# A change to a kernel

A Trainium2 kernel in raw Bass. Each change is traced through the code before it is run; then its result is given, and at the end why.

## The inputs

From the reference program:

~~~python
kernel_name = 'mk_metaformer_d1_conv_nchw384_r2_755444'
~~~

The reference program's inputs, by name, type and shape:

~~~text
x: float32 [16, 192, 32, 32]
L0_conv_weight: float32 [192, 1, 7, 7]
L0_ffn_W1: float32 [768, 192]
L0_ffn_b1: float32 [768]
L0_ffn_W2: float32 [192, 768]
L0_ffn_b2: float32 [192]
~~~

## The kernel

This version passes the check below.

~~~python
import concourse.bass as bass
from concourse import mybir
from contextlib import ExitStack
F32 = mybir.dt.float32
F16 = mybir.dt.float16
ALU = mybir.AluOpType
ACT = mybir.ActivationFunctionType
AX = mybir.AxisListType
P = 128
B, C, H, W = 16, 192, 32, 32
PIX = H * W
HID = 4 * C
KS, PAD = 7, 3
GROUPS = 5
C1 = C - P
HALF = PIX // 2
QTR = HALF // 2
RB = 4
NB = H // RB
NN = B * NB
PAIRS = B // 2
SG = 16
NSG = C // SG
BLK = NN * SG
CG = 4
NCG = C // CG
UW = 64
NQ = 3 * RB
WW = CG * NQ * W
KW = CG // 2 * KS * W
KP = 8
XSC = 16.0
QB, QEPS = 128.0, 1e-5
CLIP = 127.99999237060547
MT = HID // P
RP1 = HID // GROUPS // 3
RP2 = C // GROUPS
FT = (B // GROUPS * GROUPS) * 2
GT = FT // GROUPS
OW = HALF + QTR
WTN = (3 * HID + MT * C) // 2
PREP = 14
ARENA = 52480
YR, Y2R = 9, 8
YC = 3
KEPT = 4
LAGA = GT
LAGH = LAGA + 1
LAG2 = LAGH + 1
LAGE = LAG2 + 1
LAGF = LAGE + GT
VBLK = {k: (0, 1, 2, 3, 8, 9, 10) if k < PAIRS - 2 else tuple(range(9)) for k in range(PAIRS)}
BATCH = ((0, 2), (2, 6), (6, 10), (10, 15))
BSTEP = (-2, -1, 0, 1)
FREED = {3: 2, 4: 3, 5: 3, 6: 4, 7: 4, 8: 4}
PNORM = range(1, 8)
THIRD, FOURTH = 5, 26
BUFS = [(0, 1, 0, 1, 0, 2)[u] if u <= THIRD else (1, 0, 2)[u % 3] if u < FOURTH else (3, 2, 1, 0)[(u - FOURTH) % 4]
        for u in range(NCG)]
ROOM = {THIRD: 3, FOURTH: 23}
HA, HL, LP = 2, 4, 3
LAST = FT - LAGH
ORDER = {False: (*range(HA, MT), *range(HA)), True: (*range(LP, MT), *range(LP))}
def build(nc, x, cw, w1, b1, w2, b2, out):
    ctx = ExitStack()
    with ctx:
        arena = ctx.enter_context(nc.sbuf_tensor("arena", [P, ARENA], F32))
        def view(at, words, dt=F32):
            v = arena[:, at:at + words]
            return v if dt == F32 else v.bitcast(dt)
        def sb(name, shape, dt=F32):
            return ctx.enter_context(nc.sbuf_tensor(name, shape, dt))
        def sem(name):
            return ctx.enter_context(nc.semaphore(name))
        kz_d = nc.dram_tensor("kz_d", (NCG, W, CG * KS * W), F32).ap()
        park_d = nc.dram_tensor("park_d", (2 * (B - KEPT), P, RB * C), F32).ap()
        X1 = view(0, NN * C).rearrange("p (n c) -> p n c", n=NN)
        XB = NN * C
        XN = view(XB, C * NN).rearrange("p (c n) -> p c n", c=C)
        R = XB + C * NN
        PW = 3 * PIX
        nat = [view(at, PW).rearrange("p (s n) -> p s n", s=3) for at in (XB - 2 * NB * C, R)]
        KX = view(2 * 2 * NB * C, W * KW)[0:2 * NCG].rearrange("p (w s a u) -> p w s a u", w=W, s=CG // 2, a=KS)
        spare = XB + WW + WTN + GROUPS * (3 * C + HID)
        wb_at = [R, R + WW, XB, spare]
        assert WW <= NN * CG * ROOM[THIRD] and spare + WW <= XB + NN * CG * ROOM[FOURTH]
        WF = [view(at, WW) for at in wb_at]
        WB = [w.rearrange("p (c d m) -> p d c m", d=3, c=CG) for w in WF]
        at = XB + WW
        WT = view(at, WTN)
        W1A, W1M, W1Q = [WT[:, i * HID // 2:(i + 1) * HID // 2].bitcast(F16) for i in range(3)]
        W2T = WT[:, 3 * HID // 2:WTN].bitcast(F16).rearrange("p (m c) -> p m c", m=MT)
        at += WTN
        w1w = view(at, GROUPS * 3 * C).rearrange("p (g n) -> p g n", g=GROUPS)
        at += GROUPS * 3 * C
        w2w = view(at, GROUPS * HID).rearrange("p (g n) -> p g n", g=GROUPS)
        assert at + GROUPS * HID <= XB + 6 * BLK
        w1s = [w1w[:, g, 0:3 * C // 2].bitcast(F16).rearrange("p (r c) -> p r c", r=3) for g in range(GROUPS)]
        w2s = [w2w[:, g, 0:HID // 2].bitcast(F16).rearrange("p (m f) -> p m f", m=MT) for g in range(GROUPS)]
        TT = view(XB, 2 * 3 * HALF // 2, F16).rearrange("p (r k n) -> p r k n", r=2, k=3)
        assert 3 * HALF <= WW
        at = XB + WW + WTN
        TN = view(at, 2 * RB * C).rearrange("p (r j c) -> p r j c", r=2, j=RB)
        at += 2 * RB * C
        Y2 = view(at, Y2R * OW).rearrange("p (r n) -> p r n", r=Y2R)
        ST2 = view(at, 5 * NB * 6).rearrange("p (n k) -> p n k", n=5 * NB)
        DF2 = view(at + 5 * NB * 6, 5 * NB)
        at += Y2R * OW
        XL = [view(at + i * C * RB, C * RB).rearrange("p (n c) -> p n c", n=RB) for i in range(3)]
        at += 3 * C * RB
        XF = [view(at + i * C * RB, C * RB).rearrange("p (n c) -> p n c", n=RB) for i in range(2)]
        at += 2 * C * RB
        HI = view(at, MT * HALF, F16).rearrange("p (r m n) -> p r m n", r=2, m=MT)
        SA = view(at, NN * 6).rearrange("p (n k) -> p n k", n=NN)
        assert at + NN * 6 <= XB + 8 * BLK and at >= XB + 4 * BLK
        at += MT * HALF
        YB = at
        at = ARENA - P - P // 2
        assert YB + YC * MT * HALF <= at and R + PW <= at and R + 2 * WW <= at
        ones, ident = view(at, P), view(at + P, P // 2, F16)
        KK = 2 * KS * KS
        kraw, kacc = [view(7 * 2 * NB * C - (2 - k) * KK, KK)[0:2 * NCG].rearrange("p (s a b) -> p s a b", s=CG // 2, a=KS)
                      for k in range(2)]
        identf = sb("identf", [P, P])
        b1s = sb("b1s", [P, MT])
        b2s = sb("b2s", [P, 2])
        eps = sb("eps", [P, 2])
        ST = sb("ST", [P, 2 * NB, 6])
        DF = sb("DF", [P, 2 * NB])
        SM = sb("SM", [P, NN])
        VR = sb("VR", [P, NN])
        wsum = sb("wsum", [P, 2 * GROUPS])
        wmean = sb("wmean", [P, 2 * GROUPS])
        am = sb("am", [P, GT])
        am2 = sb("am2", [P, GT])
        gm = sb("gm", [P, 10])
        gs = sb("gs", [P, 2])
        bank = [ctx.enter_context(nc.psum_tensor(f"bank{i}", [P, 512], F32)) for i in range(8)]
        cps = bank[0:4]
        t1a = bank[4][:, 0:480].bitcast(F16)
        t1b = bank[5][:, 0:480].bitcast(F16)
        t2 = [bank[2 + m // 3][:, (m % 3) * 96:(m % 3) * 96 + 95].bitcast(F16).rearrange("p (g q) -> p g q", g=GROUPS)
              for m in range(MT)]
        m1p = bank[0:2]
        m2a, m2b = bank[2], bank[3]
        tA, tB = bank[4], bank[5]
        xA, xB = bank[6], bank[7]
        row = xB[0:1, QTR:QTR + P]
        top = [xB[:, QTR + P + k:QTR + P + k + 1] for k in range(2)]
        consts = sem("consts"); zeroed = sem("zeroed"); ld_k = sem("ld_k"); ker_step = sem("ker_step")
        st_ker = [sem(f"st_ker{i}") for i in range(W // KP)]
        ld_x = [sem(f"ld_x{i}") for i in range(2)]
        tr1 = sem("tr1"); ev_x = sem("ev_x")
        bn = sem("bn"); mom = sem("mom"); bnA = sem("bnA"); mixA = sem("mixA"); mix = sem("mix"); vsum = sem("vsum"); var = sem("var")
        sd = sem("sd"); rs = sem("rs"); nm = sem("nm")
        xnA = sem("xnA"); xnV = sem("xnV"); blank = sem("blank")
        ld_wb = [sem(f"ld_wb{i}") for i in range(4)]
        conv = sem("conv"); cev = sem("cev")
        ld_w = sem("ld_w"); ld_b = sem("ld_b"); bias_step = sem("bias_step")
        prep_sum = sem("prep_sum"); prep_tot = sem("prep_tot"); prep_mean = sem("prep_mean")
        prep_sign = sem("prep_sign"); prep_t = sem("prep_t"); prep_done = sem("prep_done")
        st_pk = [sem(f"st_pk{k}") for k in range(PAIRS)]; ld_l = [sem(f"ld_l{i}") for i in range(3)]; ld_f = [sem(f"ld_f{i}") for i in range(2)]
        tnv = sem("tnv"); trP = sem("trP"); trQ = sem("trQ"); thi = sem("thi"); tlo = sem("tlo")
        mm1 = sem("mm1"); ev1 = sem("ev1"); amx = sem("amx")
        gmx = sem("gmx"); gall = sem("gall"); gsc_t = sem("gsc_t"); gsc = sem("gsc")
        gelu = sem("gelu"); hiA = sem("hiA"); hiV = sem("hiV"); lo2 = sem("lo2"); lo2v = sem("lo2v")
        mm2 = [sem("mm2a"), sem("mm2b")]; ev2 = sem("ev2"); amx2 = sem("amx2")
        gmx2 = sem("gmx2"); gtr = [sem(f"gtr{i}") for i in range(2)]; gone = [sem(f"gone{i}") for i in range(2)]; gall2 = sem("gall2"); gsc2_t = sem("gsc2_t"); gsc2 = sem("gsc2")
        xps = sem("xps"); xpl = sem("xpl"); ld_g = [sem(f"ld_g{i}") for i in range(GT - 1)]; fin = sem("fin"); f15 = sem("f15")
        st_o = [sem(f"st_o{i}") for i in range(Y2R)]; st_f15 = sem("st_f15")
        block = ctx.enter_context(nc.Block())
        def x1half(h, parked):
            return X1[:, RB * h:RB * h + RB, :] if parked is None or h < 2 * KEPT else parked
        def yslot(u):
            r = u % YR
            at = YB + r * MT * HALF if r < YC else KEPT * NB * C + (r - YC) * MT * HALF
            return view(at, MT * HALF).rearrange("p (g n) -> p g n", n=QTR)
        def low_half(u, m0, m1):
            y = yslot(u)[:, 2 * m0:2 * m1, :].bitcast(F16)
            return y.rearrange("p g (n e) -> p g n e", e=2)[:, :, :, 0]
        def hib(u, m0, m1):
            return HI[:, u % 2, m0:m1, :].rearrange("p m (h n) -> p (m h) n", n=QTR)
        def ha(u):
            return HL if u >= LAST else HA
        def lows(u):
            return 2 * (u + 1) if u < LAST else 2 * LAST + u + 1 - LAST
        early = list(range(FT - GT + 1, FT))
        at = XB + WW + WTN
        XE = [*XL, *(view(at + i * RB * C, RB * C).rearrange("p (n c) -> p n c", n=RB) for i in range(2))]
        turned = {v: pair for v, pair in zip(early, ((bank[0], bank[1]), (tA, tB), (m2a, m2b), (xA, xB), (bank[0], bank[1])))}
        def turn(u):
            return turned.get(u, (xA, xB))
        def conv_out_parts(g):
            return X1[:, :, g * CG:(g + 1) * CG], cps[g % 4][:, :].rearrange("p (c n) -> p n c", c=CG)
        def uses(u):
            return BUFS[:u + 1].count(BUFS[u])
        def user_before(u):
            return max((k for k in range(u) if BUFS[k] == BUFS[u]), default=-1)
        def mean1(k):
            return SM[:, 2 * NB * (k % 3):2 * NB * (k % 3 + 1)]
        def var1(k):
            return VR[:, 2 * NB * (k % 3):2 * NB * (k % 3 + 1)]
        KER_STEPS = 8 + W + 1
        def unit_pieces(k):
            return [i for i in range(W // KP) if i * KP * KW < (k - 1) * 2 * NB * C and (i + 1) * KP * KW > (k - 2) * 2 * NB * C]
        def batch_of(i):
            return next(k for k, (a, z) in enumerate(BATCH) if a <= i < z)
        def taken(i):
            return batch_of(i) + 1
        def load_bands(q, u, rows):
            q.wait_ge(blank, 1 if u < THIRD else 2 if u < FOURTH else 3)
            if user_before(u) >= 0:
                q.wait_ge(conv, user_before(u) + 1)
            for r in rows:
                dst = WF[BUFS[u]][r * W:(r + 1) * W].rearrange("p (c q) -> p c q", c=CG)
                q.dma_start(dst[:, :, (r + 1) * W:(r + 1 + KS) * W], kz_d[u].rearrange("w (c q) -> w c q", c=CG)) \
                    .then_inc(ld_wb[BUFS[u]], 16)
        def store_upper(q, u, slot, done):
            for e in range(2):
                at = u % 2 * HALF + e * QTR
                q.dma_start(out[u // 2, P:C, at:at + QTR], Y2[e * C1:(e + 1) * C1, slot, HALF:OW]).then_inc(done, 16)
        @block.sync
        def _(sp):
            for h in range(2):
                sp.dma_start(kraw[h * NCG:(h + 1) * NCG], cw.rearrange("(g h s) o a b -> h g (s o) a b", h=2, s=CG // 2)[h]) \
                    .then_inc(ld_k, 16)
            def load_x(k):
                t = nat[k % 2]
                sp.dma_start(t[:, 0:2, :], x[2 * k:2 * k + 2, 0:P, :].rearrange("b c n -> c b n")).then_inc(ld_x[k % 2], 16)
                for e in range(2):
                    sp.dma_start(t[e * C1:(e + 1) * C1, 2, :], x[2 * k + e, P:C, :]).then_inc(ld_x[k % 2], 16)
            load_x(0)
            load_x(1)
            for k in range(2, PAIRS):
                i = k - 2
                if i < W // KP:
                    sp.wait_ge(ker_step, 8 + KP * (i + 1))
                    for h in range(2):
                        sp.dma_start(kz_d[:, KP * i:KP * (i + 1), h * KW:(h + 1) * KW],
                                     KX[h * NCG:(h + 1) * NCG, KP * i:KP * (i + 1)].rearrange("p w s a u -> p w (s a u)")) \
                            .then_inc(st_ker[i], 16)
                sp.wait_ge(tr1, NB * (k - 1))
                load_x(k)
            for done in st_ker:
                sp.wait_ge(done, 32)
            for u in range(NCG):
                load_bands(sp, u, range(RB) if u < 2 else range(RB // 2))
            sp.wait_ge(cev, NCG)
            for k in range(KEPT // 2, PAIRS):
                a = 4 * (k - KEPT // 2)
                sp.dma_start(park_d[a:a + 4].rearrange("h p m -> p h m"), X1[:, 2 * NB * k:2 * NB * (k + 1), :]
                             .rearrange("p (h n) c -> p h (n c)", h=4)).then_inc(st_pk[k], 16)
            def bring_on(h):
                sp.dma_start(XL[h % 3].rearrange("p n c -> p (n c)"), park_d[h - 2 * KEPT]).then_inc(ld_l[h % 3], 16)
            def bring_back(h):
                sp.dma_start(XF[h % 2].rearrange("p n c -> p (n c)"), park_d[h - 2 * KEPT]).then_inc(ld_f[h % 2], 16)
            def store(u, slot, done):
                b, half = u // 2, u % 2
                sp.dma_start(out[b, 0:P, half * HALF:(half + 1) * HALF], Y2[:, slot, 0:HALF]).then_inc(done, 16)
                if u not in early:
                    store_upper(sp, u, slot, done)
            for h in range(2):
                sp.wait_ge(f15, 2 * (h + 1))
                store(FT + h, Y2R - 2 + h, st_f15)
            sp.wait_ge(st_pk[KEPT // 2], 16)
            for h in range(2 * KEPT, 2 * KEPT + 3):
                bring_on(h)
            bring_back(2 * KEPT)
            bring_back(2 * KEPT + 1)
            for k in range(KEPT // 2 + 1, PAIRS):
                sp.wait_ge(st_pk[k], 16)
            for s in range(FT + LAGF + 2):
                h = s + 1
                if 2 * KEPT + 3 <= h < FT:
                    sp.wait_ge(tnv, h - 2)
                    bring_on(h)
                u = s - LAGF - 1
                if 0 <= u < FT:
                    sp.wait_ge(fin, u + 1)
                    store(u, u % Y2R, st_o[u % Y2R])
                    if 2 * KEPT <= u < early[0] - 2:
                        bring_back(u + 2)
                if s == FT:
                    sp.wait_ge(tnv, FT)
                    for i, h in enumerate(early):
                        if i == 3:
                            sp.wait_ge(trQ, FT)
                        sp.dma_start(XE[i].rearrange("p n c -> p (n c)"), park_d[h - 2 * KEPT]).then_inc(ld_g[i], 16)
            for r in range(Y2R):
                sp.wait_ge(st_o[r], 48 * len(range(r, FT, Y2R)))
            sp.wait_ge(st_f15, 96)
        @block.gpsimd
        def _(pool):
            def diagonal(m):
                pool.affine_select(out=m, in_=m, compare_op=ALU.not_equal, fill=1.0, base=0,
                                   pattern=[[-1, P]], channel_multiplier=1).then_inc(consts, 1)
            pool.memset(identf[:, :], 0.0).then_inc(consts, 1)
            pool.wait_ge(consts, 1)
            diagonal(identf[:, :])
            pool.memset(eps[:, 0:1], 1e-6).then_inc(consts, 1)
            pool.memset(eps[:, 1:2], 1e-5 / (XSC * XSC)).then_inc(consts, 1)
            pool.memset(KX[:, W // 2:], 0.0).then_inc(zeroed, 1)
            pool.memset(ident, 0.0).then_inc(consts, 1)
            pool.wait_ge(consts, 5)
            diagonal(ident)
            pool.memset(ones, 1.0).then_inc(consts, 1)
            pool.wait_ge(tr1, NB * PAIRS)
            for i in range(6):
                last = pool.memset(view(R + i * WW // 3, WW // 3), 0.0)
            last.then_inc(blank, 1)
            pool.wait_ge(conv, ROOM[THIRD])
            pool.memset(WF[2], 0.0).then_inc(blank, 1)
            pool.wait_ge(conv, ROOM[FOURTH])
            pool.memset(WF[3], 0.0).then_inc(blank, 1)
            pool.wait_ge(conv, ROOM[FOURTH] + 1)
            for q in range(GROUPS):
                pool.dma_start(w1w[0:RP1, q, :], w1[q * 3 * RP1:(q + 1) * 3 * RP1, :]
                               .rearrange("(p r) c -> p (r c)", r=3)).then_inc(ld_w, 16)
                pool.dma_start(w2w[0:RP2, q, :], w2[q * RP2:(q + 1) * RP2, :]).then_inc(ld_w, 16)
            for m in (W1A, W1M, W1Q):
                pool.memset(m[:, GROUPS * 3 * RP1:], 0.0).then_inc(prep_done, 1)
            pool.memset(W2T[:, :, GROUPS * RP2:], 0.0).then_inc(prep_done, 1)
            def normal(h):
                pool.wait_ge(nm, PAIRS + taken(h // 2))
                if h == PNORM[0]:
                    pool.wait_ge(tnv, h)
                if h >= 2:
                    pool.wait_ge(trQ, h - 1)
                for jj in range(RB):
                    n = RB * h + jj
                    last = pool.tensor_scalar(TN[:, h % 2, jj, :], X1[:, n, :], VR[:, n:n + 1], SM[:, n:n + 1], ALU.mult, ALU.add)
                last.then_inc(tnv, 1)
            for h in PNORM:
                normal(h)
            def low(u, m0, m1):
                for m in range(m0, m1):
                    last = pool.tensor_tensor(out=low_half(u, m, m + 1), in0=yslot(u)[:, 2 * m:2 * m + 2, :],
                                              in1=hib(u, m, m + 1), op=ALU.subtract)
                last.then_inc(lo2, 1)
            for u in range(LAST):
                pool.wait_ge(hiV, u + 1)
                low(u, HA, MT)
                pool.wait_ge(hiA, u + 1)
                low(u, 0, HA)
            for u in range(LAST, FT):
                pool.wait_ge(hiA, u + 1)
                low(u, 0, LP)
        @block.scalar
        def _(act):
            act.dma_start(b1s[:, :], b1.rearrange("(m p) -> p m", p=P), allow_slow_non_contiguous=True).then_inc(ld_b, 16)
            act.dma_start(b2s[:, 0:1], b2[0:P].rearrange("(p o) -> p o", o=1)).then_inc(ld_b, 16)
            for e in range(2):
                act.dma_start(b2s[e * C1:(e + 1) * C1, 1:2], b2[P:C].rearrange("(p o) -> p o", o=1)).then_inc(ld_b, 16)
            act.wait_ge(consts, 4)
            def bring(k):
                for j in range(NB):
                    t = NB * k + j
                    act.wait_ge(tr1, t + 1)
                    if j == 0:
                        for i in unit_pieces(k):
                            act.wait_ge(st_ker[i], 32)
                    if t == NB * 6:
                        act.wait_ge(ker_step, KER_STEPS)
                    if t == NB * (PAIRS - 1):
                        act.wait_ge(tr1, NB * (PAIRS - 1))
                    n = 2 * NB * k + j
                    act.activation(X1[:, n:n + NB + 1:NB, :], bank[t % 8][:, 0:2 * C].rearrange("p (b c) -> p b c", b=2),
                                   ACT.Copy).then_inc(ev_x, 1)
            def deviation(k):
                act.wait_ge(var, k + 1)
                v = var1(k)
                act.activation(v, v, ACT.Sqrt, bias=eps[:, 0:1], scale=1.0 / C).then_inc(sd, 1)
            def normal1(k):
                act.wait_ge(nm, k + 1)
                for n in range(2 * NB):
                    if n not in VBLK[k]:
                        b = 2 * NB * k + n
                        last = act.activation(XN[:, :, b], X1[:, b, :], ACT.Identity, bias=mean1(k)[:, n:n + 1],
                                              scale=var1(k)[:, n:n + 1])
                last.then_inc(xnA, 1)
            for k in range(PAIRS + 1):
                if k == PAIRS - 1:
                    bring(k)
                if k:
                    deviation(k - 1)
                if k < PAIRS - 1:
                    bring(k)
                if k:
                    normal1(k - 1)
            def sign(dst, src, mean):
                act.activation(dst, src, ACT.Sign, bias=mean, scale=1.0).then_inc(prep_sign, 1)
            def signs(i):
                if i < GROUPS:
                    sign(w1s[i][0:RP1], w1w[0:RP1, i, :].rearrange("p (r c) -> p r c", r=3), wmean[0:RP1, i:i + 1])
                else:
                    q = i - GROUPS
                    sign(w2s[q][0:RP2], w2w[0:RP2, q, :].rearrange("p (m f) -> p m f", m=MT),
                         wmean[0:RP2, GROUPS + q:GROUPS + q + 1])
            for done in st_ker:
                act.wait_ge(done, 32)
            for g in range(2, NCG):
                load_bands(act, g, range(RB // 2, RB))
                if g >= 38:
                    act.wait_ge(prep_mean, 2)
                    signs(g - 38)
            n = GROUPS * 3 * RP1
            act.wait_ge(prep_t, 1)
            for dst, src, ch in ((W1A, t1a, slice(0, P)), (W1Q, t1b, slice(0, P)), (W1M, t1a, slice(0, C1)),
                                 (W1M, t1b, slice(C1, P))):
                o = dst[ch, 0:n].rearrange("p (g q r) -> p g r q", g=GROUPS, r=3)
                i = src[ch, :].rearrange("p (g r q) -> p g r q", g=GROUPS, r=3)[:, :, :, 0:RP1]
                act.activation(o, i, ACT.Copy).then_inc(prep_done, 1)
            def second_weights():
                act.wait_ge(prep_t, 2)
                for m in range(MT):
                    act.activation(W2T[:, m, 0:GROUPS * RP2].rearrange("p (g q) -> p g q", g=GROUPS), t2[m], ACT.Copy) \
                        .then_inc(prep_done, 1)
            def x_alone(h):
                act.wait_ge(xps, h + 1)
                act.activation(Y2[:, Y2R - 2 + h, 0:HALF], xA[:, :], ACT.Copy).then_inc(f15, 1)
                act.activation(Y2[:, Y2R - 2 + h, HALF:OW], xB[:, 0:QTR], ACT.Copy).then_inc(f15, 1)
            def deviation2(k):
                a, z = BATCH[k]
                cols = slice(a * NB, z * NB)
                act.wait_ge(var, PAIRS + k + 1)
                act.activation(VR[:, cols], VR[:, cols], ACT.Sqrt, bias=eps[:, 1:2],
                               scale=1.0 / (C * XSC * XSC)).then_inc(sd, 1)
            def token_high(h):
                if h >= 2:
                    act.wait_ge(mm1, MT * (h - 1))
                act.wait_ge(trP, h + 1)
                act.activation(TT[:, h % 2, 0, :], tA[:, :], ACT.Copy).then_inc(thi, 1)
                act.wait_ge(trQ, h + 1)
                act.activation(TT[:, h % 2, 1, :], tB[:, :], ACT.Copy).then_inc(thi, 1)
            def hidden(s, m):
                c = s * MT + m
                act.wait_ge(mm1, c + 1)
                if m == 0:
                    if s >= YR:
                        act.wait_ge(mm2[1], s - YR + 1)
                    elif s >= YC:
                        act.wait_ge(st_pk[KEPT // 2 + s - YC], 16)
                        act.wait_ge(f15, 4)
                        act.wait_ge(var, PAIRS + FREED[s])
                act.activation(yslot(s)[:, 2 * m:2 * m + 2, :], m1p[c % 2][:, :].rearrange("p (h n) -> p h n", h=2),
                               ACT.Identity, bias=b1s[:, m:m + 1], scale=1.0).then_inc(ev1, 1)
            def gelus(u, part):
                act.wait_ge(gsc, u // GT + 1)
                y = yslot(u)[:, 4 * part:4 * part + 4, :]
                act.activation(y, y, ACT.Gelu, scale=gm[:, 5:6]).then_inc(gelu, 1)
            def high(u, m0, m1):
                act.wait_ge(gelu, 3 * (u + 1))
                if u >= 2:
                    act.wait_ge(mm2[1], u - 1)
                last = act.activation(hib(u, m0, m1), yslot(u)[:, 2 * m0:2 * m1, :], ACT.Copy)
                if m1 == ha(u):
                    last.then_inc(hiA, 1)
            def result(u, part):
                if part == 0:
                    if u >= Y2R:
                        act.wait_ge(st_o[u % Y2R], 48 * (u // Y2R))
                    elif u >= Y2R - 2:
                        act.wait_ge(st_f15, 48 * (u - Y2R + 3))
                    act.wait_ge(mm2[0], u + 1)
                    act.activation(Y2[:, u % Y2R, 0:HALF], m2a[:, :], ACT.Identity, bias=b2s[:, 0:1], scale=1.0).then_inc(ev2, 1)
                else:
                    act.wait_ge(mm2[1], u + 1)
                    act.activation(Y2[:, u % Y2R, HALF:OW], m2b[:, 0:QTR], ACT.Identity, bias=b2s[:, 1:2], scale=1.0) \
                        .then_inc(ev2, 1)
            for s in range(-2, FT + LAGF):
                if s == -2:
                    second_weights()
                    deviation2(0)
                    x_alone(0)
                    x_alone(1)
                u, k, w, first = s - LAGA, s - LAGH, s - LAGE, s % GT == 0
                if s > FT and 0 <= w < FT:
                    result(w, 0)
                for m in range(MT):
                    if 0 <= s < FT:
                        hidden(s, m)
                    if m < 2 and 0 <= k < FT and 2 * m < ha(k):
                        high(k, 2 * m, 2 * m + 2)
                    if m == 0 and 0 <= w < FT:
                        result(w, 1)
                    if m == MT - 1 and 0 <= s - LAG2 and s < FT:
                        result(s - LAG2, 0)
                    if m == 2 and 0 <= s + 1 < FT:
                        token_high(s + 1)
                    if m >= 3 and 0 <= u < FT and not first:
                        gelus(u, m - 3)
                    for b in range(1, len(BATCH)):
                        if BSTEP[b] + 1 == s and m == 3:
                            deviation2(b)
                if 0 <= u < FT and first:
                    for part in range(3):
                        gelus(u, part)
            for u in early:
                act.wait_ge(fin, u + 1)
                store_upper(act, u, u % Y2R, st_o[u % Y2R])
        @block.vector
        def _(dve):
            v = nc.vector
            dve.wait_ge(ld_k, 32)
            rev = slice(None, None, -1)
            def rot(s, k):
                w = kraw[:, s, :, :]
                if k == 1:
                    return w[:, :, rev].rearrange("p a b -> p b a")
                if k == 2:
                    return w[:, rev, rev]
                return w[:, rev, :].rearrange("p a b -> p b a")
            n = 0
            for k in (1, 2, 3):
                for s in range(2):
                    v.tensor_tensor(out=kacc[:, s, :, :], in0=(kraw if k == 1 else kacc)[:, s, :, :], in1=rot(s, k),
                                    op=ALU.add).then_inc(ker_step, 1)
                n += 2
                dve.wait_ge(ker_step, n)
            v.tensor_scalar(kacc, kacc, 0.25, None, ALU.mult).then_inc(ker_step, 1)
            v.memset(KX[:, 0:W // 2], 0.0).then_inc(ker_step, 1)
            dve.wait_ge(ker_step, 8)
            for w in range(W):
                if w == W // 2:
                    dve.wait_ge(zeroed, 1)
                u0, u1 = max(0, w - PAD), min(W, w + PAD + 1)
                cols = kacc[:, :, rev, w + PAD + 1 - u1:w + PAD + 1 - u0]
                v.tensor_copy(KX[:, w, :, :, u0:u1], cols[:, :, :, rev]).then_inc(ker_step, 1)
            v.memset(wsum[:, :], 0.0).then_inc(ker_step, 1)
            MIX = 9
            def have(kk):
                k = max(0, kk - PAIRS)
                return min(kk, PAIRS) * 2 * NB + sum(q - p for p, q in BATCH[:k]) * NB
            def merge(kk, st, df, sm, vr):
                dve.wait_ge(bn, have(kk + 1))
                v.tensor_tensor(out=df, in0=st[:, :, 1], in1=st[:, :, 4], op=ALU.subtract).then_inc(mom, 1)
                v.tensor_tensor(out=sm, in0=st[:, :, 1], in1=st[:, :, 4], op=ALU.add).then_inc(mom, 1)
                v.tensor_tensor(out=vr, in0=st[:, :, 2], in1=st[:, :, 5], op=ALU.add).then_inc(mom, 1)
                dve.wait_ge(mom, 4 * kk + 3)
                v.tensor_tensor(out=df, in0=df, in1=df, op=ALU.mult).then_inc(mom, 1)
                dve.wait_ge(mom, 4 * kk + 4)
                v.scalar_tensor_tensor(out=vr, in0=df, scalar=float(C // 4), in1=vr, op0=ALU.mult, op1=ALU.add).then_inc(vsum, 1)
                v.tensor_scalar(sm, sm, -0.5, None, ALU.mult).then_inc(var, 1)
            def stats1(k):
                if k >= 3:
                    dve.wait_ge(xnA, k - 2)
                    dve.wait_ge(xnV, k - 2)
                for j in range(NB):
                    if k == PAIRS - 1 and j == NB // 2:
                        factors1(k - 1)
                    dve.wait_ge(ev_x, NB * k + j + 1)
                    for n in (j, j + NB):
                        v.bn_stats(ST[:, n, :], X1[:, 2 * NB * k + n, :]).then_inc(bn, 1)
                merge(k, ST[:, 0:2 * NB, :], DF[:, 0:2 * NB], mean1(k), var1(k))
            def factors1(k):
                mul, add = var1(k), mean1(k)
                dve.wait_ge(sd, k + 1)
                v.reciprocal(mul, mul).then_inc(rs, 1)
                dve.wait_ge(rs, k + 1)
                v.tensor_tensor(out=add, in0=add, in1=mul, op=ALU.mult).then_inc(nm, 1)
            def normal1(k):
                mul, add = var1(k), mean1(k)
                dve.wait_ge(nm, k + 1)
                for n in VBLK[k]:
                    b = 2 * NB * k + n
                    last = v.tensor_scalar(XN[:, :, b], X1[:, b, :], mul[:, n:n + 1], add[:, n:n + 1], ALU.mult, ALU.add)
                last.then_inc(xnV, 1)
            for k in range(PAIRS + 1):
                if 0 < k < PAIRS - 1:
                    factors1(k - 1)
                    normal1(k - 1)
                if k < PAIRS:
                    stats1(k)
                if k == PAIRS - 1:
                    normal1(k - 1)
                if k == PAIRS:
                    factors1(k - 1)
                    normal1(k - 1)
            def weight_sums(q):
                dve.wait_ge(ld_w, 32 * GROUPS)
                v.reduce_sum(wsum[0:RP1, q:q + 1], w1w[0:RP1, q, :], axis=AX.X).then_inc(prep_sum, 1)
                v.reduce_sum(wsum[0:RP2, GROUPS + q:GROUPS + q + 1], w2w[0:RP2, q, :], axis=AX.X).then_inc(prep_sum, 1)
            def weight_means():
                dve.wait_ge(prep_tot, 1)
                v.tensor_scalar(wmean[:, 0:GROUPS], bank[4][:, 0:GROUPS], -1.0 / (3 * RP1 * C), None, ALU.mult) \
                    .then_inc(prep_mean, 1)
                v.tensor_scalar(wmean[:, GROUPS:], bank[4][:, GROUPS:2 * GROUPS], -1.0 / (RP2 * HID), None, ALU.mult) \
                    .then_inc(prep_mean, 1)
                dve.wait_ge(ld_b, 64)
                v.tensor_scalar(b1s[:, :], b1s[:, :], XSC, None, ALU.mult).then_inc(bias_step, 1)
            def lower_statistics(a, z):
                for n in range(a, z):
                    v.bn_stats(SA[:, n, :], X1[:, n, 0:P]).then_inc(bnA, 1)
            def lower_whole():
                dve.wait_ge(bnA, NN)
                v.tensor_tensor(out=SA[:, :, 0], in0=SA[:, :, 1], in1=SA[:, :, 4], op=ALU.add).then_inc(mixA, 1)
                v.tensor_tensor(out=SA[:, :, 3], in0=SA[:, :, 1], in1=SA[:, :, 4], op=ALU.subtract).then_inc(mixA, 1)
                v.tensor_tensor(out=SA[:, :, 2], in0=SA[:, :, 2], in1=SA[:, :, 5], op=ALU.add).then_inc(mixA, 1)
                dve.wait_ge(mixA, 2)
                v.tensor_tensor(out=SA[:, :, 3], in0=SA[:, :, 3], in1=SA[:, :, 3], op=ALU.mult).then_inc(mixA, 1)
                dve.wait_ge(mixA, 4)
                v.scalar_tensor_tensor(out=SA[:, :, 2], in0=SA[:, :, 3], scalar=float(P // 4), in1=SA[:, :, 2], op0=ALU.mult,
                                       op1=ALU.add).then_inc(mixA, 1)
            PARTS = 14
            for g in range(NCG):
                dve.wait_ge(conv, g + 1)
                dst, src = conv_out_parts(g)
                v.tensor_tensor(out=dst, in0=src, in1=dst, op=ALU.add).then_inc(cev, 1)
                if g == 32:
                    dve.wait_ge(cev, P // CG)
                if 32 <= g < 32 + PARTS:
                    lower_statistics((g - 32) * NN // PARTS, (g - 31) * NN // PARTS)
                if 28 <= g < 28 + GROUPS:
                    weight_sums(g - 28)
                if g == 35:
                    weight_means()
                if g == 32 + PARTS:
                    lower_whole()
            def statistics(k):
                a, z = BATCH[k]
                for n in range(a * NB, z * NB):
                    v.bn_stats(ST2[:, n - a * NB, :], X1[:, n, P:C]).then_inc(bn, 1)
                n0, n1, m = a * NB, z * NB, (z - a) * NB
                sa, sb_, sm, vr, df = SA[:, n0:n1, :], ST2[:, 0:m, :], SM[:, n0:n1], VR[:, n0:n1], DF2[:, 0:m]
                at = MIX * k
                if k == 0:
                    dve.wait_ge(mixA, 5)
                dve.wait_ge(bn, have(PAIRS + k + 1))
                v.tensor_tensor(out=sb_[:, :, 0], in0=sb_[:, :, 1], in1=sb_[:, :, 4], op=ALU.add).then_inc(mix, 1)
                v.tensor_tensor(out=sb_[:, :, 3], in0=sb_[:, :, 1], in1=sb_[:, :, 4], op=ALU.subtract).then_inc(mix, 1)
                v.tensor_tensor(out=df, in0=sb_[:, :, 2], in1=sb_[:, :, 5], op=ALU.add).then_inc(mix, 1)
                dve.wait_ge(mix, at + 2)
                v.tensor_tensor(out=sb_[:, :, 3], in0=sb_[:, :, 3], in1=sb_[:, :, 3], op=ALU.mult).then_inc(mix, 1)
                v.tensor_tensor(out=sa[:, :, 1], in0=sa[:, :, 0], in1=sb_[:, :, 0], op=ALU.subtract).then_inc(mix, 1)
                v.scalar_tensor_tensor(out=sm, in0=sa[:, :, 0], scalar=2.0, in1=sb_[:, :, 0], op0=ALU.mult,
                                       op1=ALU.add).then_inc(mix, 1)
                dve.wait_ge(mix, at + 4)
                v.scalar_tensor_tensor(out=df, in0=sb_[:, :, 3], scalar=float(C1 // 4), in1=df, op0=ALU.mult,
                                       op1=ALU.add).then_inc(mix, 1)
                dve.wait_ge(mix, at + 5)
                v.tensor_tensor(out=sa[:, :, 1], in0=sa[:, :, 1], in1=sa[:, :, 1], op=ALU.mult).then_inc(mix, 1)
                dve.wait_ge(mix, at + 7)
                v.tensor_tensor(out=vr, in0=sa[:, :, 2], in1=df, op=ALU.add).then_inc(mix, 1)
                dve.wait_ge(mix, at + 9)
                v.scalar_tensor_tensor(out=vr, in0=sa[:, :, 1], scalar=P * C1 / (4 * C), in1=vr, op0=ALU.mult,
                                       op1=ALU.add).then_inc(var, 1)
            def scales(k):
                a, z = BATCH[k]
                cols = slice(a * NB, z * NB)
                dve.wait_ge(sd, PAIRS + k + 1)
                v.reciprocal(VR[:, cols], VR[:, cols]).then_inc(rs, 1)
                dve.wait_ge(rs, PAIRS + k + 1)
                v.scalar_tensor_tensor(out=SM[:, cols], in0=SM[:, cols], scalar=-1.0 / 6.0, in1=VR[:, cols], op0=ALU.mult,
                                       op1=ALU.mult).then_inc(nm, 1)
            def normal(h):
                i, half = h // 2, h % 2
                dve.wait_ge(nm, PAIRS + taken(i))
                if i >= KEPT:
                    dve.wait_ge(ld_l[h % 3], 16 * ((h - 2 * KEPT) // 3 + 1))
                if h >= 2:
                    dve.wait_ge(trQ, h - 1)
                if h and h - 1 in PNORM:
                    dve.wait_ge(tnv, h)
                x1 = x1half(h, XL[h % 3])
                for jj in range(RB):
                    n = RB * h + jj
                    last = v.tensor_scalar(TN[:, h % 2, jj, :], x1[:, jj, :], VR[:, n:n + 1], SM[:, n:n + 1], ALU.mult, ALU.add)
                last.then_inc(tnv, 1)
            def token_low(h):
                t = TT[:, h % 2, :, :]
                dve.wait_ge(thi, 2 * h + 2)
                v.tensor_tensor(out=t[:, 2, :], in0=tB[:, :], in1=t[:, 1, :], op=ALU.subtract).then_inc(tlo, 1)
                dve.wait_ge(tlo, 2 * h + 1)
                v.tensor_tensor(out=t[0:C1, 1, :], in0=tA[0:C1, :], in1=t[0:C1, 0, :], op=ALU.subtract).then_inc(tlo, 1)
            def high(u):
                dve.wait_ge(gelu, 3 * (u + 1))
                if u >= 2:
                    dve.wait_ge(mm2[1], u - 1)
                v.tensor_copy(hib(u, ha(u), MT), yslot(u)[:, 2 * ha(u):2 * MT, :]).then_inc(hiV, 1)
                if u >= LAST:
                    dve.wait_ge(hiV, u + 1)
                    low(u, HL, MT)
                    dve.wait_ge(hiA, u + 1)
                    low(u, LP, HL)
            def low(u, m0, m1):
                v.tensor_tensor(out=low_half(u, m0, m1), in0=yslot(u)[:, 2 * m0:2 * m1, :], in1=hib(u, m0, m1),
                                op=ALU.subtract).then_inc(lo2v, 1)
            def largest(u):
                dve.wait_ge(ev1, MT * (u + 1))
                v.tensor_reduce(am[:, u % GT:u % GT + 1], yslot(u), AX.XY, ALU.max, apply_absolute_value=True).then_inc(amx, 1)
                if u % GT == GT - 1:
                    dve.wait_ge(amx, u + 1)
                    v.tensor_reduce(gm[:, 0:1], am[:, :], AX.X, ALU.max).then_inc(gmx, 1)
            def over_row(k, g):
                dve.wait_ge(gtr[k], g)
                v.tensor_reduce(gs[0:1, k:k + 1], row, AX.X, ALU.max).then_inc(gone[k], 1)
            def scale(g):
                dve.wait_ge(gall, g)
                v.tensor_scalar(gm[:, 2:3], top[0], 1.0 / XSC, QEPS, ALU.mult, ALU.add).then_inc(gsc_t, 1)
                v.reciprocal(gm[:, 3:4], top[0]).then_inc(gsc_t, 1)
                dve.wait_ge(gsc_t, 4 * g - 2)
                v.reciprocal(gm[:, 2:3], gm[:, 2:3]).then_inc(gsc_t, 1)
                dve.wait_ge(gsc_t, 4 * g - 1)
                v.tensor_scalar(gm[:, 4:5], gm[:, 2:3], QB / XSC, None, ALU.mult).then_inc(gsc_t, 1)
                dve.wait_ge(gsc_t, 4 * g)
                if g >= 2:
                    dve.wait_ge(gelu, 3 * GT * (g - 1))
                v.tensor_scalar(gm[:, 5:6], gm[:, 3:4], CLIP, gm[:, 4:5], ALU.mult, ALU.min).then_inc(gsc, 1)
            def largest2(u):
                dve.wait_ge(ev2, 2 * (u + 1))
                v.tensor_reduce(am2[:, u % GT:u % GT + 1], Y2[:, u % Y2R, :], AX.X, ALU.max,
                                apply_absolute_value=True).then_inc(amx2, 1)
                if u % GT == GT - 1:
                    dve.wait_ge(amx2, u + 1)
                    v.tensor_reduce(gm[:, 6:7], am2[:, :], AX.X, ALU.max).then_inc(gmx2, 1)
            def scale2(g):
                dve.wait_ge(gall2, g)
                v.tensor_scalar(gm[:, 8:9], top[1], QEPS, None, ALU.add).then_inc(gsc2_t, 1)
                v.reciprocal(gm[:, 7:8], top[1]).then_inc(gsc2_t, 1)
                dve.wait_ge(gsc2_t, 4 * g - 3)
                v.reciprocal(gm[:, 8:9], gm[:, 8:9]).then_inc(gsc2_t, 1)
                dve.wait_ge(gsc2_t, 4 * g - 1)
                v.tensor_scalar(gm[:, 8:9], gm[:, 8:9], QB, None, ALU.mult).then_inc(gsc2_t, 1)
                dve.wait_ge(gsc2_t, 4 * g)
                v.tensor_scalar(gm[:, 9:10], gm[:, 7:8], CLIP, gm[:, 8:9], ALU.mult, ALU.min).then_inc(gsc2, 1)
                dve.wait_ge(gsc2, g)
            def final(u):
                y = Y2[:, u % Y2R, :]
                if u in early:
                    dve.wait_ge(xpl, early.index(u) + 1)
                else:
                    dve.wait_ge(xps, 2 + u + 1)
                ta, tb = turn(u)
                v.scalar_tensor_tensor(out=y[:, 0:HALF], in0=y[:, 0:HALF], scalar=gm[:, 9:10], in1=ta[:, :], op0=ALU.mult, op1=ALU.add)
                v.scalar_tensor_tensor(out=y[:, HALF:OW], in0=y[:, HALF:OW], scalar=gm[:, 9:10], in1=tb[:, 0:QTR],
                                       op0=ALU.mult, op1=ALU.add).then_inc(fin, 1)
            dve.wait_ge(cev, NCG)
            for s in range(-2, FT + LAGF):
                for k in range(1, len(BATCH)):
                    if BSTEP[k] + 2 == s:
                        scales(k)
                g, g2 = s // GT, (s - LAGF) // GT + 1
                first, first2 = s % GT == 0 and 1 <= g <= FT // GT, (s - LAGF) % GT == 0 and 0 <= s - LAGF < FT
                if first:
                    if 0 <= s - LAGH < FT:
                        high(s - LAGH)
                    largest(s - 1)
                    if 0 <= s - LAGF < FT:
                        final(s - LAGF)
                    over_row(0, g)
                if s > 5 and s + 2 < FT:
                    normal(s + 2)
                if not first and 0 <= s - LAGH < FT:
                    high(s - LAGH)
                if first2:
                    over_row(1, g2)
                elif not first and 0 <= s - LAGF < FT:
                    final(s - LAGF)
                if first:
                    scale(g)
                elif 1 <= s <= FT:
                    largest(s - 1)
                if first2:
                    scale2(g2)
                    final(s - LAGF)
                if 0 <= s + 1 < FT:
                    token_low(s + 1)
                for k in range(len(BATCH)):
                    if BSTEP[k] == s:
                        statistics(k)
                if s == -2:
                    scales(0)
                    normal(0)
                if 0 <= s - LAGE < FT:
                    largest2(s - LAGE)
        @block.tensor
        def _(pe):
            t = nc.tensor
            pe.wait_ge(consts, 2)
            for k in range(PAIRS):
                pe.wait_ge(ld_x[k % 2], 48 * (k // 2 + 1))
                for j in range(NB):
                    n = NB * k + j
                    if n >= 8:
                        pe.wait_ge(ev_x, n - 7)
                    o = bank[n % 8][:, 0:2 * C].rearrange("p (b c) -> p b c", b=2)
                    cols = slice(j * P, (j + 1) * P)
                    for b in range(2):
                        t.transpose(o[:, b, 0:P], nat[k % 2][:, b, cols], identf[:, :])
                    t.transpose(o[:, :, P:C], nat[k % 2][:, 2, cols], identf[:, :]).then_inc(tr1, 1)
            pe.wait_ge(xnA, PAIRS)
            pe.wait_ge(xnV, PAIRS)
            pe.wait_ge(ev_x, NB * PAIRS)
            pe.wait_ge(consts, 7)
            def conv_group(g):
                if g >= 4:
                    pe.wait_ge(cev, g - 3)
                pe.wait_ge(ld_wb[BUFS[g]], 16 * RB * uses(g))
                dst = cps[g % 4]
                for c in range(CG):
                    ps = dst[:, c * NN:(c + 1) * NN].rearrange("p (i b) -> p i b", b=NB)
                    xn = XN[:, g * CG + c, :].rearrange("p (i b) -> p i b", b=NB)
                    for db in (0, 1, -1):
                        lo, hi = max(0, -db), min(NB, NB - db)
                        last = t.matmul(ps[:, :, lo:hi], WB[BUFS[g]][:, 1 - db, c, :], xn[:, :, lo + db:hi + db],
                                        start=(db == 0), stop=(db == -1))
                last.then_inc(conv, 1)
            for g in range(NCG):
                conv_group(g)
                if g == 33:
                    pe.wait_ge(prep_sum, 2 * GROUPS)
                    t.matmul(bank[4][:, 0:2 * GROUPS], ones, wsum[:, :], start=True, stop=True).then_inc(prep_tot, 1)
                if g == 43:
                    pe.wait_ge(prep_sign, GROUPS)
                    pe.wait_ge(prep_mean, 2)
                    for q in range(GROUPS):
                        for r in range(3):
                            c = (3 * q + r) * 64
                            t.transpose(t1a[:, c:c + RP1], w1s[q][0:RP1, r, 0:P], ident[0:RP1, 0:RP1])
                            last = t.transpose(t1b[:, c:c + RP1], w1s[q][0:RP1, r, C1:C], ident[0:RP1, 0:RP1])
                    last.then_inc(prep_t, 1)
            def x_back(h, parked, done=xps):
                x1 = x1half(h, parked)
                ta, tb = turn(h)
                for jj in range(RB):
                    t.transpose(ta[:, jj * P:(jj + 1) * P], x1[:, jj, 0:P], identf[:, :])
                for jj in range(2):
                    t.transpose(tb[:, jj * P:(jj + 1) * P], x1[:, 2 + jj, C1:C], identf[:, :])
                for jj in range(2):
                    last = t.transpose(tb[0:C1, jj * P:(jj + 1) * P], x1[:, jj, P:C], identf[:, :])
                last.then_inc(done, 1)
            def tokens(h):
                pe.wait_ge(tnv, h + 1)
                if h >= 1:
                    pe.wait_ge(tlo, 2 * h)
                for jj in range(RB):
                    last = t.transpose(tA[:, jj * P:(jj + 1) * P], TN[:, h % 2, jj, 0:P], identf[:, :])
                last.then_inc(trP, 1)
                for jj in range(RB):
                    last = t.transpose(tB[:, jj * P:(jj + 1) * P], TN[:, h % 2, jj, C1:C], identf[:, :])
                last.then_inc(trQ, 1)
            def hidden(s, m):
                c = s * MT + m
                if m == 0:
                    pe.wait_ge(tlo, 2 * s + 2)
                if c >= 2:
                    pe.wait_ge(ev1, c - 1)
                o = m1p[c % 2][:, :]
                fs = slice(m * P, (m + 1) * P)
                t.matmul(o, W1A[:, fs], TT[:, s % 2, 0, :], start=True, stop=False)
                t.matmul(o, W1M[:, fs], TT[:, s % 2, 1, :], start=False, stop=False)
                t.matmul(o, W1Q[:, fs], TT[:, s % 2, 2, :], start=False, stop=True).then_inc(mm1, 1)
            def as_row(k, largest, g):
                pe.wait_ge(largest, g)
                t.transpose(row, gm[:, 6 * k:6 * k + 1], identf[:, :]).then_inc(gtr[k], 1)
            def to_all(k, done, g):
                pe.wait_ge(gone[k], g)
                t.matmul(top[k], ones[0:1, :], gs[0:1, k:k + 1], start=True, stop=True).then_inc(done, 1)
            def products(u, m):
                return hib(u, m, m + 1), low_half(u, m, m + 1)
            def lower(u, i):
                order = ORDER[u >= LAST]
                m = order[i]
                if i == 0:
                    if u < LAST:
                        pe.wait_ge(lo2, lows(u) - 1)
                    if u >= 1:
                        pe.wait_ge(ev2, 2 * u - 1)
                if u >= LAST and m >= LP:
                    pe.wait_ge(lo2v, 2 * (u - LAST) + (1 if m >= HL else 2))
                if m == 0:
                    pe.wait_ge(lo2, lows(u))
                o = m2a[:, :].rearrange("p (h n) -> p h n", h=2)
                for n, src in enumerate(products(u, m)):
                    last = t.matmul(o, W2T[:, m, 0:P], src, start=(i == n == 0), stop=(i == MT - 1 and n == 1))
                if i == MT - 1:
                    last.then_inc(mm2[0], 1)
            def upper(u):
                if u >= 1:
                    pe.wait_ge(ev2, 2 * u)
                for m in range(MT):
                    for n, src in enumerate(products(u, m)):
                        for e in range(2):
                            last = t.matmul(m2b[e * C1:(e + 1) * C1, 0:QTR], W2T[:, m, P:C], src[:, e, :],
                                            start=(m == n == 0), stop=(m == MT - 1 and n == 1))
                last.then_inc(mm2[1], 1)
            pe.wait_ge(cev, NCG)
            for s in range(-2, FT + LAGF):
                if s == -2:
                    pe.wait_ge(prep_sign, 2 * GROUPS)
                    for m in range(MT):
                        for q in range(GROUPS):
                            last = t.transpose(t2[m][:, q, :], w2s[q][0:RP2, m, :], ident[0:RP2, 0:RP2])
                    last.then_inc(prep_t, 1)
                    for half in range(2):
                        if half:
                            pe.wait_ge(f15, 2)
                        x_back(FT + half, None)
                    continue
                v, u = s + 1 - LAGF, s - LAG2
                if s == -1:
                    tokens(0)
                if s == 0:
                    pe.wait_ge(prep_done, PREP)
                    pe.wait_ge(bias_step, 1)
                g, g2 = s // GT, (s - LAGF) // GT + 1
                first, first2 = s % GT == 0 and 1 <= g <= FT // GT, (s - LAGF) % GT == 0 and 0 <= s - LAGF < FT
                for m in range(MT):
                    if 0 <= s < FT:
                        hidden(s, m)
                    if 0 <= u < FT:
                        lower(u, m)
                    if m == 1 and 0 <= s < FT - 1:
                        tokens(s + 1)
                    if first and m == 2:
                        pe.wait_ge(f15, 4)
                        if s >= LAGF:
                            pe.wait_ge(fin, min(FT, s - LAGF + 1))
                        as_row(0, gmx, g)
                    if first and m == 3:
                        to_all(0, gall, g)
                    if first2 and m == 0:
                        as_row(1, gmx2, g2)
                    if first2 and m == 1:
                        to_all(1, gall2, g2)
                    if m == 4 and 0 <= v < early[0]:
                        if first:
                            pe.wait_ge(gsc, g)
                        pe.wait_ge(f15, 4)
                        if v:
                            pe.wait_ge(fin, v)
                        if v >= 2 * KEPT:
                            pe.wait_ge(ld_f[v % 2], 16 * ((v - 2 * KEPT) // 2 + 1))
                        x_back(v, XF[v % 2])
                if 0 <= u < FT:
                    upper(u)
                if s == FT + 1:
                    pe.wait_ge(ev1, MT * FT)
                    pe.wait_ge(ld_g[0], 16)
                    x_back(early[0], XE[0], xpl)
                    pe.wait_ge(tlo, 2 * FT)
                    pe.wait_ge(ld_g[1], 16)
                    x_back(early[1], XE[1], xpl)
                if s == FT + LAGF - GT:
                    pe.wait_ge(ev2, 2 * FT)
                    pe.wait_ge(ld_g[2], 16)
                    x_back(early[2], XE[2], xpl)
            for i in (3, 4):
                pe.wait_ge(fin, early[i] - 3)
                pe.wait_ge(ld_g[i], 16)
                x_back(early[i], XE[i], xpl)
def kernel(x, L0_conv_weight, L0_ffn_W1, L0_ffn_b1, L0_ffn_W2, L0_ffn_b2):
    import numpy as np
    import concourse.bacc as bacc
    from concourse.bass_utils import run_bass_kernel_spmd
    nc = bacc.Bacc("TRN2", target_bir_lowering=False, num_devices=1)
    arrays, args = {}, []
    for name, a in (("x", np.asarray(x).reshape(B, C, PIX)), ("cw", L0_conv_weight), ("w1", L0_ffn_W1),
                    ("b1", L0_ffn_b1), ("w2", L0_ffn_W2), ("b2", L0_ffn_b2)):
        a = np.ascontiguousarray(a)
        arrays[name] = a
        args.append(nc.dram_tensor(name, a.shape, mybir.dt.from_np(a.dtype), kind="ExternalInput").ap())
    out = nc.dram_tensor("out", (B, C, PIX), F32, kind="ExternalOutput").ap()
    build(nc, *args, out)
    r = run_bass_kernel_spmd(nc, [arrays], core_ids=[0])
    return r.results[0]["out"].reshape(B, C, H, W)
~~~

## The check

Each version is built for the chip and then run in the instruction-level simulator with its race detector on. The run must end, and the outputs must be finite and agree with the reference within bounds. A version can fail by a data race, a semaphore race, a deadlock, NaN or inf, wrong values, a read of memory that it has not written, or a refusal by the build. The simulator fills memory that was never written with NaN and refuses most reads of bytes that still belong to an earlier tile.

## Change 1, to the kernel above

~~~diff
--- before.py
+++ after.py
@@ -216,9 +216,8 @@
                 q.dma_start(dst[:, :, (r + 1) * W:(r + 1 + KS) * W], kz_d[u].rearrange("w (c q) -> w c q", c=CG)) \
                     .then_inc(ld_wb[BUFS[u]], 16)
         def store_upper(q, u, slot, done):
-            for e in range(2):
-                at = u % 2 * HALF + e * QTR
-                q.dma_start(out[u // 2, P:C, at:at + QTR], Y2[e * C1:(e + 1) * C1, slot, HALF:OW]).then_inc(done, 16)
+            at = u % 2 * HALF
+            q.dma_start(out[u // 2, P:C, at:at + HALF].rearrange("c (e n) -> e c n", e=2), Y2[:, slot, HALF:OW]).then_inc(done, 16)
         @block.sync
         def _(sp):
             for h in range(2):
@@ -287,8 +286,8 @@
                             sp.wait_ge(trQ, FT)
                         sp.dma_start(XE[i].rearrange("p n c -> p (n c)"), park_d[h - 2 * KEPT]).then_inc(ld_g[i], 16)
             for r in range(Y2R):
-                sp.wait_ge(st_o[r], 48 * len(range(r, FT, Y2R)))
-            sp.wait_ge(st_f15, 96)
+                sp.wait_ge(st_o[r], 32 * len(range(r, FT, Y2R)))
+            sp.wait_ge(st_f15, 64)
         @block.gpsimd
         def _(pool):
             def diagonal(m):
@@ -458,9 +457,9 @@
             def result(u, part):
                 if part == 0:
                     if u >= Y2R:
-                        act.wait_ge(st_o[u % Y2R], 48 * (u // Y2R))
+                        act.wait_ge(st_o[u % Y2R], 32 * (u // Y2R))
                     elif u >= Y2R - 2:
-                        act.wait_ge(st_f15, 48 * (u - Y2R + 3))
+                        act.wait_ge(st_f15, 32 * (u - Y2R + 3))
                     act.wait_ge(mm2[0], u + 1)
                     act.activation(Y2[:, u % Y2R, 0:HALF], m2a[:, :], ACT.Identity, bias=b2s[:, 0:1], scale=1.0).then_inc(ev2, 1)
                 else:
@@ -778,7 +777,7 @@
             t = nc.tensor
             pe.wait_ge(consts, 2)
             for k in range(PAIRS):
-                pe.wait_ge(ld_x[k % 2], 48 * (k // 2 + 1))
+                pe.wait_ge(ld_x[k % 2], 32 * (k // 2 + 1))
                 for j in range(NB):
                     n = NB * k + j
                     if n >= 8:
~~~

### Trace

1. The diff, hunk by hunk.
 - `store_upper`: two DMAs per call (one per `e`) become one. The destination is `out[u // 2, P:C, at:at + HALF]` viewed as `"c (e n) -> e c n"`, the source is `Y2[:, slot, HALF:OW]`, and `done` gets one increment of 16 instead of two.
 - SP tail: `st_o[r]` is awaited at 32 per use instead of 48, and `st_f15` at 64 instead of 96.
 - ACT `result`, part 0: `st_o[u % Y2R]` at `32 * (u // Y2R)`, and `st_f15` at `32 * (u - Y2R + 3)`.
 - PE start: `ld_x[k % 2]` at `32 * (k // 2 + 1)` instead of 48 times that. It guards `nat[k % 2]`.

2. Does the new store move the same bytes? `Y2[:, slot, HALF:OW]` has 128 partitions by 256 words (HALF = 512, QTR = 256, OW = 768). The old loop sent partitions 0..63 to columns `at..at+255` and 64..127 to `at+256..at+511`, over channels 128..191. The new destination has shape [2, 64, 256] with steps 256, 1024, 1. Its order is e, then c, then n, so element 64·e + c meets partition 64·e + c. For u = 0, partition 64 goes to channel 128, column 256, as before. For u = 27, b = 13 and at = 512, with the same split. The value mapping agrees.

3. Is the operand pair legal? The SBUF side takes partitions from dim 0 with a step of one row, which is what the Trainium skill's SBUF page asks. The DRAM side has a 3-D pattern against a 2-D one, with 32768 elements on each side and contiguous last runs of 256 words. The Trainium skill does not say that both sides need equal rank, and the builder's own test is not printed. A refusal is possible but not shown. The outer dim of 2 confines the copy to few engines. The DMA page says that the sequencer then writes the remaining increment itself, so the full 16 still marks completion.

4. Do the `st_o` counts agree? For u not in `early`, SP `store` issues one lower DMA and `store_upper` one, so 32. B = 16 and GROUPS = 5 give FT = 30 and GT = 6, so `early` is 25..29. For those, SP issues the lower part and ACT the upper, again 32. Slot 0 serves u = 0, 8, 16, 24, four uses, so the tail waits for 128 and gets 128. Slot 6 serves 6, 14, 22, three uses, 96. `result(8, 0)` waits for `st_o[0]` at 32, all that u = 0 produces; the next store on that slot follows `fin` of u = 8, which follows the result. No later increment can help meet that wait. This closes.

5. Do the `st_f15` counts agree? `store(FT + h, Y2R - 2 + h, st_f15)` runs for h = 0, 1. Units 30 and 31 are not in `early`, so each adds 32, total 64, matching the tail. `result(6, 0)` waits for 32 and `result(7, 0)` for 64. The total of 64 for u = 7 is exact. For u = 6 the wait of 32 can be met by increments of unit 31 if it completes out of order. Unit 31 is issued after `f15` reaches 4, without waiting for unit 30's completion. The earlier threshold, 48 of 96, had the same form, so is it a fault in itself? Slot 6 is Y2 row 6 and `ev_x`-style ordering does not help. A possible closing line is in `hidden`, which ACT runs before `result(6, ...)`: `act.wait_ge(st_pk[...], 16)` concerns other DMAs, which SP issues before these stores, so it does not order the stores. The threshold is therefore formally loose, but the change only scales it and this checker accepted that form. It is not counted as a new fault.

6. How much does `ld_x` receive? The producer is `load_x`, which the diff leaves untouched:
 `sp.dma_start(t[:, 0:2, :], ...).then_inc(ld_x[k % 2], 16)`, then for `e in range(2)` `sp.dma_start(t[e * C1:(e + 1) * C1, 2, :], ...).then_inc(ld_x[k % 2], 16)`.
 That is three DMAs and 48 per pair. The two upper input loads were not merged; only the output stores were.

7. First trip, k = 0. `load_x(0)` puts three DMAs in flight on `ld_x[0]`, which will reach 48. PE waits for 32 and then runs `t.transpose(o[:, b, 0:P], nat[0][:, b, cols], ...)` and `t.transpose(o[:, :, P:C], nat[0][:, 2, cols], ...)`. The latter needs both small loads, partitions 0..63 and 64..127; the former needs the large one. The value 32 can come from any two of the three, or from partial engine counts of all three. The DMA page of the Trainium skill warns that an intermediate value does not tell which bytes landed, and that DMAs of one queue are not completed in order.

8. Middle trip, k = 2. `sp.wait_ge(tr1, NB * (k - 1))` with k = 2 asks for 8, so pair 0 is transposed before `load_x(2)` rewrites `nat[0]`. PE now waits for 64. By then 48 should have come from pair 0, so 16 of the 48 of pair 2 are enough. Last trip on this semaphore, k = 6: the threshold is 128, while 144 have already come from k = 0, 2, 4, so the wait is met before any byte of pair 6 has landed. Pair 5 is similar on `ld_x[1]`: threshold 96 with 96 from k = 1 and 3.

9. Is there another order that closes this? PE has only `consts` and, for n >= 8, `ev_x` ahead of the transposes; both come from POOL and ACT and say nothing of loads. SP never waits on `ld_x`. Nothing orders the third load before the PE read. The missed order also lets PE read stale or unwritten `nat`, and makes a data race.

10. Weighing. The store rewrite moves the right bytes and its counts agree, with the unequal ranks left as a smaller doubt about the build. The `ld_x` threshold is certain to be wrong: 32 awaited where three unordered DMAs give 48, from the first pair on. The wait at k = 0 can be met by different increments, which is the semaphore race; the unordered reads of `nat` follow from it as a data race. The forecast is a failure, with the semaphore race reported first.

Verdict before the run: it fails with a semaphore race (chance of passing: 3 in 100).

### Result

The version failed with a semaphore race.

~~~text
SemaphoreRace: PE (I-3852) waits for semaphore $108 ld_x0 >= 32, which can be met by SP (I-54) (incremented it to 16), SP (I-55) (incremented it to 32) and also by SP (I-55) (incremented it to 32), SP (I-56) (incremented it to 48): on hardware the wait may pass after either.
~~~

## Trying a fix

Steps 6 and 7 found this fault: I-54, I-55 and I-56 are the three loads of `load_x(0)`, and PE's wait for `ld_x0 >= 32` at I-3852 counts any two. A repair must make PE await all three, 48 per pair; the store counts stay.

~~~diff
--- before.py
+++ after.py
@@ -778,5 +778,5 @@
             pe.wait_ge(consts, 2)
             for k in range(PAIRS):
-                pe.wait_ge(ld_x[k % 2], 32 * (k // 2 + 1))
+                pe.wait_ge(ld_x[k % 2], 48 * (k // 2 + 1))
                 for j in range(NB):
                     n = NB * k + j
~~~

At 48 per use the wait counts every load of its pair, and the next loads on that semaphore follow `tr1`, hence the wait. The merged store remains, with 32 per unit on `st_o` and `st_f15`. The remaining risk is that store: its unequal ranks, its outer dim of 2, and the wait for 32 on `st_f15`, whose unit 31 increments need an order. The kernel's passing form had the same `st_f15` pattern, so a pass is likely. Chance of passing: 87 in 100.

The patched version failed with a semaphore race.

~~~text
SemaphoreRace: Activation (I-1616) waits for semaphore $199 st_f15 >= 32, which can be met by SP (I-301) (incremented it to 32) and also by SP (I-304) (incremented it to 64): on hardware the wait may pass after either.
~~~

### A second try, on top of the first

The run shows the `ld_x` fault gone; step 5 had seen this one and let it pass. ACT's `result(6, 0)`, I-1616, waits for `st_f15 >= 32`. Units 30 and 31 each add 32; SP's I-301 brings the count to 32 and I-304 to 64. SP issues unit 31's stores after `f15` reaches 4, awaiting no completion of unit 30, so unit 31's increments can stand in for unit 30's. The old 48 of 96 had that form; likely the merged store, with its outer dim of 2 and hence another spread over engines, lost an order that the two 64-partition stores had. A repair can make the wait count unit 30 alone. One semaphore per unit does that exactly and keeps SP from waiting between stores. The `st_o` waits are exact: each slot's next store follows the result.

~~~diff
--- before.py
+++ after.py
@@ -168,5 +168,5 @@
         gmx2 = sem("gmx2"); gtr = [sem(f"gtr{i}") for i in range(2)]; gone = [sem(f"gone{i}") for i in range(2)]; gall2 = sem("gall2"); gsc2_t = sem("gsc2_t"); gsc2 = sem("gsc2")
         xps = sem("xps"); xpl = sem("xpl"); ld_g = [sem(f"ld_g{i}") for i in range(GT - 1)]; fin = sem("fin"); f15 = sem("f15")
-        st_o = [sem(f"st_o{i}") for i in range(Y2R)]; st_f15 = sem("st_f15")
+        st_o = [sem(f"st_o{i}") for i in range(Y2R)]; st_f15 = [sem(f"st_f15{i}") for i in range(2)]
         block = ctx.enter_context(nc.Block())
         def x1half(h, parked):
@@ -261,5 +261,5 @@
             for h in range(2):
                 sp.wait_ge(f15, 2 * (h + 1))
-                store(FT + h, Y2R - 2 + h, st_f15)
+                store(FT + h, Y2R - 2 + h, st_f15[h])
             sp.wait_ge(st_pk[KEPT // 2], 16)
             for h in range(2 * KEPT, 2 * KEPT + 3):
@@ -288,5 +288,6 @@
             for r in range(Y2R):
                 sp.wait_ge(st_o[r], 32 * len(range(r, FT, Y2R)))
-            sp.wait_ge(st_f15, 64)
+            for done in st_f15:
+                sp.wait_ge(done, 32)
         @block.gpsimd
         def _(pool):
@@ -460,5 +461,5 @@
                         act.wait_ge(st_o[u % Y2R], 32 * (u // Y2R))
                     elif u >= Y2R - 2:
-                        act.wait_ge(st_f15, 32 * (u - Y2R + 3))
+                        act.wait_ge(st_f15[u - Y2R + 2], 32)
                     act.wait_ge(mm2[0], u + 1)
                     act.activation(Y2[:, u % Y2R, 0:HALF], m2a[:, :], ACT.Identity, bias=b2s[:, 0:1], scale=1.0).then_inc(ev2, 1)
~~~

Each of the two semaphores now gets exactly 32, from one lower and one upper store. `result(6, 0)` waits on the first and `result(7, 0)` on the second, so no foreign increment can meet either, and the SP tail awaits both. One more semaphore is needed, and the message numbers the old one 199, below the 256 of a NeuronCore. What remains is an order elsewhere that the merged store may have lost; the printed `st_o` waits show none. Chance of passing: 88 in 100.

The patched version passed the check.

The run bears out both repairs together: PE's 48 per pair and one semaphore for each of units 30 and 31. That cures the fault, keeps the merged store and costs one more semaphore. It does not show which order, if any, the two 64-partition stores had kept; the second try's "likely" remains a guess. The patched version was not run on a chip.

## Why change 1 failed

Two waits fell to one rule. For a wait for at least a count, an increment that it did not count is harmless when ordered after the wait, or after the increments that it counted; ordered neither before nor after the wait, nor after those increments, it races where it can stand in for one that the wait counts. The messages show such pairs. The DMA page of the Trainium skill gives the hardware reason: DMAs in flight on one semaphore finish independently, and only the full count means that all data landed.

On `ld_x`, `48 * (k // 2 + 1)` protected the loads before the change, because PE then needed every increment issued so far. A chip would be harmed by the lower count too: PE could transpose bytes that have not landed (not run).

On `st_f15`, a wait for half of the total is exact only if something orders the second unit's increments. No printed wait makes SP hold the second unit's stores until the first unit's have completed. The check accepted the half count with two upper stores per unit and refused it with one, so scaling the threshold alone did not preserve what the check had accepted.

The trace in hindsight. Steps 6 to 9 decided the first failure, and the message confirms step 7's first-trip reading. Step 8 overstates one detail: its 144 and 96 are the increments issued by then, and under the lowered waits nothing ensures that all of them have come. Step 5 is the weak one: it saw that unit 31 could help meet the wait of unit 30, then excused it because "the change only scales it". That holds for the threshold alone; the change also replaces two 64-partition upper stores by one with an outer dim of 2. Its acceptance rested on a guess about the checker, and the first try's run refuted it. Step 10's "its counts agree" is right for the sums, but equal sums do not order the increments that the first `st_f15` wait leaves out. The passing run settles step 3's doubt, since the build accepted the unequal ranks, and agrees with the mapping in step 2. The data race on `nat` named in steps 9 and 10 has the same cause as the `ld_x` fault, and the patched version shows none.

To carry over. When DMAs are merged and semaphore thresholds are rescaled, recount for each semaphore the DMAs that still increment it. A wait below the total in flight does not say which of them landed, unless the increments that it does not count are ordered after those that it counts. Where it must mean one group of DMAs, order the other groups' increments after the wait or after that group's increments, or give each group its own semaphore.
